# A change to a kernel

A Trainium2 kernel in raw Bass. Each change is traced through the code before it is run; then its result is given, and at the end why.

## The inputs

The reference program's inputs, by name, type and shape:

~~~text
r_dense_t: float32 [512, 256]
ids: int32 [512, 26]
tbl_0: float32 [1000, 64]
tbl_1: float32 [125000, 64]
tbl_2: float32 [1000, 64]
tbl_3: float32 [12500, 64]
tbl_4: float32 [12500, 64]
tbl_5: float32 [12500, 64]
tbl_6: float32 [1000, 64]
tbl_7: float32 [12500, 64]
tbl_8: float32 [1000, 64]
tbl_9: float32 [1250, 64]
tbl_10: float32 [125000, 64]
tbl_11: float32 [1250, 64]
tbl_12: float32 [1250, 64]
tbl_13: float32 [1000, 64]
tbl_14: float32 [1000, 64]
tbl_15: float32 [1250, 64]
tbl_16: float32 [1000, 64]
tbl_17: float32 [1250, 64]
tbl_18: float32 [125000, 64]
tbl_19: float32 [1000, 64]
tbl_20: float32 [1250, 64]
tbl_21: float32 [1000, 64]
tbl_22: float32 [12500, 64]
tbl_23: float32 [1000, 64]
tbl_24: float32 [1000, 64]
tbl_25: float32 [1000, 64]
W_top1: float32 [768, 512]
b_top1: float32 [512]
W_top2: float32 [512, 256]
b_top2: float32 [256]
W_top3: float32 [256, 1]
L0_rec_Wd: float32 [128, 256]
L0_rec_gd: float32 [128]
L0_rec_bd: float32 [128]
L0_rec_Ws: float32 [128, 64]
L0_rec_gs: float32 [128]
L0_rec_bs: float32 [128]
L0_rec_Wsi: float32 [32, 26]
L0_rec_gsi: float32 [32]
L0_rec_bsi: float32 [32]
L0_rec_Wl: float32 [512, 528]
L0_rec_gl: float32 [512]
L0_rec_bl: float32 [512]
~~~

## The kernel

This version passes the check below. Parts that the changes do not touch are left out, as marked.

~~~python
from contextlib import ExitStack
import numpy as np
import concourse.bass as bass
from concourse import mybir
ALU = mybir.AluOpType
ACT = mybir.ActivationFunctionType
AX = mybir.AxisListType
F32 = mybir.dt.float32
I32 = mybir.dt.int32
P = 128
VOCAB = [1000, 125000, 1000, 12500, 12500, 12500, 1000, 12500, 1000, 1250, 125000, 1250, 1250, 1000,
         1000, 1250, 1000, 1250, 125000, 1000, 1250, 1000, 12500, 1000, 1000, 1000]
NF = len(VOCAB)
D = 64
EW = 128
PR = 32
B = 512
CHUNKS = B // P
HALF = P // 2
TILES = HALF * NF // P
QUARTERS = 4
QB = HALF // QUARTERS
SLOTS = CHUNKS * QUARTERS
SPAN = 6
MAXD = 512
USED = 384
DENSE = 256
H1 = 512
# ... lines 29 to 32 left out
KU = USED // P
KD = DENSE // P
EPS = 1e-5
def pair_pieces():
    pieces, at = [], 0
    for band in (0, 1, 3, 2):
        pair, end = BAND * BAND * band, PR * BAND
        while pair < end:
            number = min(end - pair, P - at % P)
# ... lines 42 to 45 left out
PIECES = pair_pieces()
KZ = PIECES[-1][0] + 1
# ... lines 48 to 54 left out
def mix_parts(q):
    parts = []
    for t in range(TILES):
        lo = max(q * QB, first_sample(t))
        hi = min((q + 1) * QB, (P * (t + 1) - 1) // NF + 1)
        if lo < hi:
            parts.append((t, lo - first_sample(t), lo - q * QB, hi - lo))
    return parts
PACK = {}
for _name, _width in (("eye", P), ("ws", EW), ("wsi", PR), ("gs", 1), ("gd", 1), ("bd", 1),
                      ("gl", USED // P), ("bl", USED // P), ("b1", H1 // P), ("b2", H2 // P), ("w3", H2 // P)):
    _at = max([end for _, end in PACK.values()], default=0)
    PACK[_name] = (_at, _at + _width)
PACKED = max(end for _, end in PACK.values())
PAIR_PACK = {}
for _name, _width in (("gsi_p", KZ), ("gsi_c", KZ), ("bsi_p", KZ), ("bsi_c", KZ), ("gsi_m", 1), ("is_p", KZ * MOMENTS),
                      ("is_c", KZ * MOMENTS)):
    _at = max([end for _, end in PAIR_PACK.values()], default=0)
    PAIR_PACK[_name] = (_at, _at + _width)
PAIR_COLUMNS = max(end for _, end in PAIR_PACK.values())
def tower(nc, table, ids, offs, small, row_w, owner, dense_t, wd_t, pairs, wl, w1, w2, z_dram, s_dram, out):
    with ExitStack() as ctx:
        def sb(name, shape, dt=F32):
            return ctx.enter_context(nc.sbuf_tensor(name, shape, dt))
        def psum(name, shape):
            return ctx.enter_context(nc.psum_tensor(name, shape, F32))
        def sem(name):
            return ctx.enter_context(nc.semaphore(name))
        turn_ps = psum("turn_ps", [P, 512])
        quad_ps = psum("quad_ps", [P, 512])
        mix_ps = psum("mix_ps", [P, 512])
        dots_ps = psum("dots_ps", [P, 512])
# ... lines 87 to 94 stand in the diff
        h1_ps = [quad_ps[:], mix_ps[:], proj_ps[:, 0, :], proj_ps[:, 1, :]]
        h2_ps = [o_ps[:], dots_ps[:]]
        h2_last_ps = o_turn_ps
# ... lines 98 to 108 left out
        f_sb = sb("f_sb", [P, 2, 2, 512])
        y_sq = sb("y_sq", [P, 2 * QB, PR])
        var_p = sb("var_p", [P, 2 * QB])
        std_p = sb("std_p", [P, 2 * QB])
        rstd_p = sb("rstd_p", [P, 2 * QB])
        feats = sb("feats", [P, 2, 2 * QB, PR + 2])
        z_mine = sb("z_mine", [P, CHUNKS, PR + 1, PR])
        moments = sb("moments", [MOMENTS, CHUNKS, 4, PR])
        z_pairs = sb("z_pairs", [P, KZ, 4, PR])
        moment_cols = sb("moment_cols", [MOMENTS, P])
        z_last = sb("z_last", [P, KZ, 4, PR])
        moment_last = sb("moment_last", [MOMENTS, P])
        small_sb = sb("small_sb", [P, PACKED])
        eye_sb, ws_sb, wsi_sb, gs_sb, gd_sb, bd_sb, gl_sb, bl_sb, b1_sb, b2_sb, w3_sb = (
# ... lines 123 to 126 left out
        wl_bias = sb("wl_bias", [P, KZ])
        pick_p = sb("pick_p", [P, KZ, MOMENTS])
        pick_c = sb("pick_c", [P, KZ, MOMENTS])
        pick = sb("pick", [P, KZ, MOMENTS])
        one_w = sb("one_w", [P, KZ])
# ... lines 132 to 146 left out
        proj_w = sb("proj_w", [P, EW])
# ... lines 148 to 153 left out
        x_rstd = sb("x_rstd", [P, B])
        x_unit = sb("x_unit", [P, B])
        x_sb = sb("x_sb", [P, B])
# ... lines 157 to 164 stand in the diff
        o_std = sb("o_std", [P, 1])
        o_rstd = sb("o_rstd", [P, 1])
        o_unit = sb("o_unit", [P, USED])
        o_sb = sb("o_sb", [P, KU, B])
        h1_dense = sb("h1_dense", [P, H1 // P, B])
        h1_sb = sb("h1_sb", [P, H1 // P, B])
        h2_sb = sb("h2_sb", [P, H2 // P, B])
        y_out = sb("y_out", [P, CHUNKS])
        ids_in, small_in, mixw_in, dense_in = sem("ids_in"), sem("small_in"), sem("mixw_in"), sem("dense_in")
        w1_in, wl_in, w2_in, out_done = sem("w1_in"), sem("wl_in"), sem("w2_in"), sem("out_done")
        pairs_in, w1_dense_in = sem("pairs_in"), sem("w1_dense_in")
        gathered = [[sem(f"gathered{chunk}_{q}") for q in range(QUARTERS)] for chunk in range(CHUNKS)]
        rows_ready = sem("rows_ready")
        consts = sem("consts")
        prep_dve, prep_pe, prep_act = sem("prep_dve"), sem("prep_pe"), sem("prep_act")
        turned, cols_ready, quad_done, var_ready, std_ready, unit_ready = (
            sem(n) for n in ("turned", "cols_ready", "quad_done", "var_ready", "std_ready", "unit_ready"))
        mixed, f_ready, projected, sq_ready, ssq_ready, stdp_ready = (
            sem(n) for n in ("mixed", "f_ready", "projected", "sq_ready", "ssq_ready", "stdp_ready"))
        y_ready, x_placed, dotted, z_saved, z_moved, z_last_moved = (
            sem(n) for n in ("y_ready", "x_placed", "dotted", "z_saved", "z_moved", "z_last_moved"))
        chain = sem("chain")
        prod_done, rstdn_done, rstdp_done = (sem(n) for n in ("prod_done", "rstdn_done", "rstdp_done"))
        xsum_done, xsum_saved, pick_ready, moment_done, moment_saved, moment_ready = (
            sem(n) for n in ("xsum_done", "xsum_saved", "pick_ready", "moment_done", "moment_saved", "moment_ready"))
        o_done, osq_done, ovar_done, ostd_done, orstd_done, o_scaled, o_turned, o_saved, x_ready, moments_ready = (
# ... lines 191 to 225 stand in the diff
            sp.dma_start(offs_sb[:], offs).then_inc(ids_in, 16)
            sp.dma_start(small_sb[:], small).then_inc(small_in, 16)
            sp.dma_start(wd_sb[:], wd_t).then_inc(dense_in, 16)
            sp.dma_start(dense_sb[:], dense_t).then_inc(dense_in, 16)
            sp.dma_start(w1_sb[:, KU:KU + KD, :], w1[:, KU:KU + KD, :]).then_inc(w1_dense_in, 16)
# ... lines 231 to 234 left out
            sp.dma_start(w1_sb[:, 0:KU, :], w1[:, 0:KU, :]).then_inc(w1_in, 16)
            for q in range(1, QUARTERS):
                sp.wait_ge(gathered[0][q], 32 * tiles_of(q)[1])
                begin, end = (q - 1) * KZ // 3, q * KZ // 3
                sp.dma_start(wl_sb[:, begin:end, :], wl[:, begin:end, :]).then_inc(wl_in, 16)
            sp.dma_start(w2_sb[:], w2).then_inc(w2_in, 16)
            def write_z(chunk):
                sp.wait_ge(z_saved, chunk * QUARTERS + QUARTERS)
                mine = z_mine[:, bass.ds(chunk, 1), :, :]
                sp.dma_start(z_dram[bass.ds(chunk, 1), :, :, :].rearrange("s b p n -> p (s b) n"),
                             mine[:, :, 1:PR + 1, :].rearrange("p s (b c) g -> p (s b) (c g)", b=BANDS)).then_inc(z_out, 16)
                sp.dma_start(s_dram[bass.ds(chunk, 1), :, :].rearrange("s p g -> p (s g)"),
                             mine[:, :, 0, :].rearrange("p s g -> p (s g)")).then_inc(z_out, 16)
                sp.wait_ge(z_out, chunk * 32 + 32)
            def read_z(chunk, pairs_on_rows, semaphore):
                for t, row, band, pair, number in PIECES:
                    sp.dma_start(pairs_on_rows[row:row + number, t, :, :],
                                 z_dram[bass.ds(chunk, 1), band, :, :].rearrange(
                                     "s (k p) (c g) -> (s p c) k g", k=4, g=PR)[pair:pair + number, :, :]
                                 ).then_inc(semaphore, 16)
                sp.dma_start(moments[0:PR, bass.ds(chunk, 1), :, :].rearrange("p s k g -> p (s k) g"),
                             s_dram[bass.ds(chunk, 1), :, :].rearrange("s (k p) g -> p (s k) g", k=4)
# ... lines 257 to 270 left out
        def _(pool):
            pool.memset(ones[:], 1.0).then_inc(consts, 1)
            pool.memset(eps[:], EPS).then_inc(consts, 1)
            pool.memset(gram[:], 0.0).then_inc(consts, 1)
# ... lines 275 to 282 stand in the diff
                            col = (chunk * TILES + t) * 2 + ab
                            pool.indirect_dma_start(
                                out=e_rows[:, chunk, t, D * ab:D * (ab + 1)], out_offset=None, in_=table,
                                in_offset=bass.IndirectOffsetOnAxis(ap=rows_sb[:, col:col + 1], axis=0),
                            ).then_inc(gathered[chunk][q], 16)
        @block.tensor
        def _(pe):
# ... lines 290 to 293 left out
            pe.transpose(turn_ps[:, 0:D], ws_c[:], eye_sb[0:D, 0:D]).then_inc(prep_pe, 1)
            pe.wait_ge(prep_act, 2)
            pe.matmul(mix_ps[:, 0:D], ws_rows[:].rearrange("p a d -> p (a d)"), ws_rows[:, 0, :], start=True,
                      stop=True).then_inc(prep_pe, 1)
            pe.wait_ge(prep_act, 3)
            pe.transpose(dots_ps[0:D, 0:EW], ws_grows[:], eye_sb).then_inc(prep_pe, 1)
            pe.wait_ge(dense_in, 32)
            pe.wait_ge(prep_dve, 3)
            for j in range(KD):
# ... lines 303 to 308 stand in the diff
                mm.then_inc(dense_done, 1)
            pe.wait_ge(w1_dense_in, 16)
# ... lines 311 to 347 stand in the diff
                    mm = pe.matmul(mix_ps[:, PR * at:PR * (at + number)], e_unit[:, t, :],
# ... lines 349 to 365 stand in the diff
                for g in range(2 * QB // 4):
                    for k in range(4):
                        f = feats[:, q % 2, 4 * g + k, :]
# ... lines 369 to 383 stand in the diff
                if is_last(chunk):
                    pairs_on_rows, moments_on_rows, bank = z_last, moment_last, o_last_ps
                    pe.wait_ge(z_last_moved, MOVES)
                    pe.wait_ge(cols_ready, SLOTS)
                else:
                    pairs_on_rows, moments_on_rows, bank = z_pairs, moment_cols, o_ps
                    pe.wait_ge(z_moved, chunk * MOVES + MOVES)
                    wait(pe, o_scaled, chunk)
                for c in part:
                    if c < KZ:
                        pe.matmul(bank[:], pairs_on_rows[:, c, :, :].rearrange("p k g -> p (k g)"), wl_sb[:, c, :],
                                  start=(c == 0), stop=False)
                    else:
                        pe.wait_ge(moments_ready, chunk + 1)
                        pe.matmul(bank[:], moments_on_rows[:], moment_w[:], start=False, stop=True).then_inc(o_done, 1)
# ... lines 399 to 432 stand in the diff
                    for j in range(H2 // P):
                        to = (h2_last_ps[:, P * j:P * (j + 1)] if turn else h2_ps[j][:, P * first:P * (first + number)])
                        mm = pe.matmul(to, w2_sb[:, c, P * j:P * (j + 1)],
                                       h1_sb[:, c, P * first:P * (first + number)],
                                       start=(c == 0 and not (turn and j)),
                                       stop=(c == H1 // P - 1), skip_group_check=True)
                        if c == H1 // P - 1:
                            mm.then_inc(h2_done, 1)
            def top_3(first, number, turn):
                pe.wait_ge(h2_ready, H2 // P * (turn + 1))
                for chunk in range(first, first + number):
                    for c in range(H2 // P):
# ... lines 445 to 458 stand in the diff
        @block.scalar
        def _(act):
            act.wait_ge(consts, 5)
# ... lines 462 to 464 left out
            for half in range(2):
                for ab in range(2):
                    last = act.copy(f_sb[D:P, half, ab, :].rearrange("p (b q) -> p b q", q=PR),
                                    quad_ps[D:P, 0:PR].unsqueeze(1).to_broadcast([P - D, QB, PR]))
            last.then_inc(prep_act, 1)
            act.wait_ge(prep_pe, 2)
            act.copy(ws_rows[:], turn_ps[:, 0:D].unsqueeze(1).to_broadcast([P, 2, D])).then_inc(prep_act, 1)
            act.activation(ws_grows[:], turn_ps[:, 0:D], ACT.Copy, scale=gs_sb[:, 0:1]).then_inc(prep_act, 1)
            act.wait_ge(prep_pe, 3)
            act.copy(gram[0:D, 0:D], mix_ps[0:D, 0:D])
            act.copy(gram[D:P, D:P], mix_ps[D:P, 0:D]).then_inc(prep_act, 1)
            act.wait_ge(prep_pe, 4)
            act.copy(proj_w[D:D + 1, :], ws_sb[D:D + 1, :])
            act.copy(proj_w[0:D, :], dots_ps[0:D, 0:EW]).then_inc(prep_act, 1)
            act.wait_ge(prep_pe, 5)
# ... lines 480 to 517 stand in the diff
                for ab in range(2):
# ... lines 519 to 526 stand in the diff
                         dots_ps[:, 0:(PR + 1) * n].rearrange("p (g c) -> p c g", c=PR + 1)).then_inc(z_saved, 1)
            def save_xsum():
                act.wait_ge(xsum_done, 1)
                act.copy(moments[PR:PR + 1, :, :, :].rearrange("p s k g -> p (s k g)"),
                         xsum_ps[PR:PR + 1, :]).then_inc(xsum_saved, 1)
            def save_moment_w():
                act.wait_ge(moment_done, 1)
                act.activation(moment_w[:], moment_ps, ACT.Copy, scale=gsi_m[0:MOMENTS, :]).then_inc(moment_saved, 1)
            def gain_wl(first, number):
                act.wait_ge(wl_mean_ready, 1)
                act.wait_ge(moment_done, 1)
# ... lines 538 to 548 stand in the diff
                else:
                    act.wait_ge(z_moved, chunk * MOVES + MOVES)
                    wait(act, o_done, chunk)
                act.copy((moment_last if is_last(chunk) else moment_cols)[:],
                         moments[:, bass.ds(chunk, 1), :, :].rearrange("p s k g -> p (s k g)")
                         ).then_inc(moments_ready, 1)
            def square_o(chunk):
                act.wait_ge(o_done, chunk + 1)
                act.activation(o_sq[:], (o_last_ps if is_last(chunk) else o_ps)[:], ACT.Square).then_inc(osq_done, 1)
            def root_o(chunk):
                act.wait_ge(ovar_done, chunk + 1)
                act.activation(o_std[:], o_var[:], ACT.Sqrt, bias=eps[:, 0:1], scale=1.0 / MAXD).then_inc(ostd_done, 1)
            def scale_o(chunk):
                act.wait_ge(orstd_done, chunk + 1)
# ... lines 563 to 592 stand in the diff
            save_o(CHUNKS - 1)
            relu_1(CHUNKS - 1, 1, 1)
# ... lines 595 to 597 left out
            act.copy(y_out[:], y_ps).then_inc(y_done, 1)
        @block.vector
        def _(dve):
# ... lines 601 to 605 left out
            def centre(out, in_, mean, width):
                link(dve.tensor_reduce(mean, in_, AX.X, ALU.add))
                link(dve.tensor_scalar(mean, mean, 1.0 / width, None, ALU.mult))
                return dve.tensor_tensor(out, in_, mean.unsqueeze(2).to_broadcast(list(in_.shape)), ALU.subtract)
            dve.wait_ge(ids_in, 32)
            dve.tensor_tensor(rows_sb[:], ids_sb[:], offs_sb[:], ALU.add).then_inc(rows_ready, 1)
# ... lines 612 to 621 left out
            dve.tensor_tensor(mixw_sb[:], row_w_sb[:].unsqueeze(2).to_broadcast(wide),
                              owner_sb[:].unsqueeze(3).to_broadcast(wide), ALU.mult).then_inc(prep_dve, 1)
            dve.wait_ge(prep_act, 7)
# ... lines 625 to 641 stand in the diff
                dve.tensor_tensor(e_prod[:, 0:2 * nt, :].rearrange("p a d -> p (a d)"), quad_ps[:, 0:P * nt],
# ... lines 643 to 650 stand in the diff
                dve.wait_ge(rstdp_done, s + 1)
                wait(dve, dotted, s - 1)
                for ab in range(2):
                    dve.tensor_tensor(feats[:, q % 2, QB * ab:QB * (ab + 1), 2:PR + 2],
# ... lines 655 to 663 stand in the diff
                wait(dve, mixed, s - QUARTERS + 1 + (q < QUARTERS - 1))
                dve.tensor_tensor(e_unit[:, t0:t0 + nt, :].rearrange("p t (a d) -> p (t a) d", d=D),
# ... lines 666 to 674 stand in the diff
                                  ALU.add).then_inc(wl_summed, 1)
                if first + number == KZ:
                    dve.wait_ge(wl_summed, 2)
                    link(dve.tensor_scalar(wl_mean[:], wl_mean[:], -1.0 / MAXD, None, ALU.mult))
                    dve.tensor_tensor(wl_bias[:], wl_mean[:], wl_gain[:], ALU.mult).then_inc(wl_mean_ready, 1)
            def choose_moments():
                dve.wait_ge(pairs_in, 16)
                shape = [P, KZ, MOMENTS]
                link(dve.tensor_tensor(pick_p[:], is_p.rearrange("p (k m) -> p k m", m=MOMENTS),
                                       bsi_c.unsqueeze(2).to_broadcast(shape), ALU.mult))
                link(dve.tensor_tensor(pick_c[:], is_c.rearrange("p (k m) -> p k m", m=MOMENTS),
                                       bsi_p.unsqueeze(2).to_broadcast(shape), ALU.mult))
                link(dve.tensor_tensor(pick[:], pick_p[:], pick_c[:], ALU.add))
                link(dve.tensor_tensor(one_w[:], bsi_p, bsi_c, ALU.mult))
                dve.tensor_scalar(pick[:, :, MOMENTS - 1], one_w[:], float(EW), None, ALU.mult).then_inc(pick_ready, 1)
                link(dve.tensor_tensor(wl_gain[:], gsi_p, gsi_c, ALU.mult))
            def centre_moment_w():
                dve.wait_ge(moment_saved, 1)
                link(dve.tensor_reduce(moment_mean[:], moment_w[:], AX.X, ALU.add))
                link(dve.tensor_scalar(moment_mean[:], moment_mean[:], 1.0 / MAXD, None, ALU.mult))
                dve.tensor_scalar(moment_w[:], moment_w[:], moment_mean[:, 0:1], None,
                                  ALU.subtract).then_inc(moment_ready, 1)
            def variance_o(chunk):
                dve.wait_ge(osq_done, chunk + 1)
                dve.tensor_reduce(o_var[:], o_sq[:], AX.X, ALU.add).then_inc(ovar_done, 1)
# ... lines 700 to 720 stand in the diff
    from concourse.bass_utils import run_bass_kernel_spmd
    a = {k: np.asarray(v) for k, v in inputs.items()}
# ... lines 723 to 726 left out
    order = np.arange(B).reshape(CHUNKS, 2, QUARTERS, QB // 4, 4).transpose(0, 4, 2, 1, 3).reshape(-1)
# ... lines 728 to 737 left out
    put("gl", columns(a["L0_rec_gl"][:USED]))
    put("bl", columns(a["L0_rec_bl"][:USED]))
# ... lines 740 to 748 left out
    first = np.array([first_sample(t) for t in range(TILES)])[:, None]
    owner = ((sample - first)[:, :, None] == np.arange(SPAN)).astype(np.float32).transpose(1, 0, 2)
    p_of, c_of = np.zeros((P, KZ), int), np.zeros((P, KZ), int)
    for t, row, band, pair, number in PIECES:
# ... lines 753 to 793 left out
~~~

## The check

Each version is built for the chip and then run in the instruction-level simulator with its race detector on. The run must end, and the outputs must be finite and agree with the reference within bounds. A version can fail by a data race, a semaphore race, a deadlock, NaN or inf, wrong values, a read of memory that it has not written, or a refusal by the build. The simulator fills memory that was never written with NaN and refuses most reads of bytes that still belong to an earlier tile.

## Change 1, to the kernel above

~~~diff
--- before.py
+++ after.py
@@ -87,8 +87,7 @@
         proj_ps = psum("proj_ps", [P, 2, 512])
         o_ps = psum("o_ps", [P, 512])
         o_turn_ps = psum("o_turn_ps", [P, 512])
-        dense_ps = [o_ps[:], o_turn_ps[:], dots_ps[:], mix_ps[:]]
-        bl_ps = o_turn_ps
+        dense_ps = [o_ps[:], o_turn_ps[:], o_ps[:], o_turn_ps[:]]
         xsum_ps = proj_ps[:, 1, :]
         moment_ps = o_ps[0:MOMENTS, :]
         o_last_ps = turn_ps
@@ -157,8 +156,6 @@
         wl_sb = sb("wl_sb", [P, KZ, MAXD])
         wl_mean = sb("wl_mean", [P, KZ])
         w1_sb = sb("w1_sb", [P, KU + KD, H1])
-        w1_g = sb("w1_g", [P, KU, H1])
-        b1_all = sb("b1_all", [P, H1 // P])
         w2_sb = sb("w2_sb", [P, H1 // P, H2])
         o_sq = sb("o_sq", [P, MAXD])
         o_var = sb("o_var", [P, 1])
@@ -191,35 +188,22 @@
             sem(n) for n in ("o_done", "osq_done", "ovar_done", "ostd_done", "orstd_done", "o_scaled", "o_turned",
                              "o_saved", "x_ready", "moments_ready"))
         wl_summed, z_out = sem("wl_summed"), sem("z_out")
-        bl_done, b1_ready, dense_done, dense_saved, wl_mean_ready, wl_ready, w1_ready, h1_summed = (
-            sem(n) for n in ("bl_done", "b1_ready", "dense_done", "dense_saved", "wl_mean_ready", "wl_ready",
-                             "w1_ready", "h1_summed"))
+        dense_done, dense_saved, wl_mean_ready, wl_ready, h1_summed, o_saved_dve = (
+            sem(n) for n in ("dense_done", "dense_saved", "wl_mean_ready", "wl_ready", "h1_summed", "o_saved_dve"))
         h1_done, h1_ready, h2_done, h2_ready, top_done, y_done = (
             sem(n) for n in ("h1_done", "h1_ready", "h2_done", "h2_ready", "top_done", "y_done"))
         block = ctx.enter_context(nc.Block())
-        def slots(stages, extra=()):
-            latest = max(late for late, _ in stages)
-            def slot(chunk, q, s):
-                for late, stage in stages:
-                    if 0 <= s - late < SLOTS:
-                        stage(chunk + (q - late) // QUARTERS, (q - late) % QUARTERS)
-                for after, work in extra:
-                    if s == after:
-                        work()
-            for s in range(SLOTS + latest):
-                slot(s // QUARTERS, s % QUARTERS, s)
+        def place(s):
+            return s // QUARTERS, s % QUARTERS
         def wait(eng, semaphore, count):
             if not isinstance(count, int) or count > 0:
                 eng.wait_ge(semaphore, count)
-        def with_last(stage):
-            def of_chunk(chunk, q):
-                if q == QUARTERS - 1:
-                    stage(chunk)
-            return of_chunk
         def is_last(chunk):
             return isinstance(chunk, int) and chunk == CHUNKS - 1
-        def in_loop(stage):
-            return with_last(lambda chunk: stage(chunk) if chunk < CHUNKS - 2 else None)
+        def o_turned_to(chunk, j):
+            if is_last(chunk) and j == KU - 1:
+                return h1_ps[H1 // P - 1][:, 0:P]
+            return o_turn_ps[:, P * j:P * (j + 1)]
         @block.sync
         def _(sp):
             sp.dma_start(ids_sb[:], ids).then_inc(ids_in, 16)
@@ -275,8 +259,14 @@
             pool.memset(proj_w[:], 0.0).then_inc(consts, 1)
             pool.memset(feats[:, :, :, 0], 1.0).then_inc(consts, 1)
             pool.wait_ge(rows_ready, 1)
+            def after_round(i):
+                if i >= 1:
+                    pool.wait_ge(dotted, i)
+                elif i == 0:
+                    pool.wait_ge(mixed, 1)
             for chunk in range(CHUNKS):
                 for q in range(QUARTERS):
+                    after_round(chunk * QUARTERS + q - 2)
                     t0, nt = tiles_of(q)
                     for t in range(t0, t0 + nt):
                         for ab in range(2):
@@ -303,6 +293,8 @@
                 mm = pe.matmul(proj_ps[:, 0, :], wd_c[:, j, :], dense_sb[:, j, :], start=(j == 0), stop=(j == KD - 1))
             mm.then_inc(prep_pe, 1)
             def top_dense(j):
+                if j >= 2:
+                    pe.wait_ge(dense_saved, j - 1)
                 for c in range(KD):
                     mm = pe.matmul(dense_ps[j], w1_sb[:, KU + c, P * j:P * (j + 1)], dense_sb[:, c, :],
                                    start=(c == 0), stop=(c == KD - 1))
@@ -311,37 +303,27 @@
             top_dense(0)
             pe.wait_ge(prep_act, 6)
             pe.matmul(proj_ps[:, 1, :], ones[:], x_sq[:], start=True, stop=True).then_inc(prep_pe, 1)
-            for j in range(1, H1 // P):
-                top_dense(j)
             def sum_x():
                 pe.wait_ge(x_ready, 1)
                 pe.matmul(xsum_ps, ones[:], x_sb[:], start=True, stop=True).then_inc(xsum_done, 1)
-                pe.wait_ge(dense_saved, H1 // P)
-            def top_bl():
-                pe.wait_ge(w1_in, 16)
-                for j in range(H1 // P):
-                    for c in range(KU):
-                        mm = pe.matmul(bl_ps[:, j:j + 1], w1_sb[:, c, P * j:P * (j + 1)], bl_sb[:, c:c + 1],
-                                       start=(c == 0), stop=(c == KU - 1))
-                mm.then_inc(bl_done, 1)
-                pe.wait_ge(xsum_saved, 1)
             def weigh_moments(first, number):
                 pe.wait_ge(wl_in, 16 * 3)
                 pe.wait_ge(pick_ready, 1)
+                pe.wait_ge(dense_saved, H1 // P)
                 for c in range(first, first + number):
                     mm = pe.matmul(moment_ps, pick[:, c, :], wl_sb[:, c, :], start=(c == 0), stop=(c == KZ - 1))
                 if first + number == KZ:
                     mm.then_inc(moment_done, 1)
-            def turn(chunk, q):
+            def turn(s):
+                chunk, q = place(s)
                 t0, nt = tiles_of(q)
-                s = chunk * QUARTERS + q
                 pe.wait_ge(gathered[chunk][q], 32 * nt)
                 wait(pe, cols_ready, s)
                 for t in range(nt):
                     mm = pe.transpose(turn_ps[:, P * t:P * (t + 1)], e_rows[:, chunk, t0 + t, :], eye_sb)
                 mm.then_inc(turned, 1)
-            def mix(chunk, q):
-                s = chunk * QUARTERS + q
+            def mix(s):
+                _, q = place(s)
                 pe.wait_ge(unit_ready, s + 1)
                 wait(pe, f_ready, 2 * s)
                 for n, (t, lo, at, number) in enumerate(mix_parts(q)):
@@ -349,17 +331,17 @@
                                    mixw_sb[:, t, lo:lo + number, :].rearrange("k b p -> k (b p)"),
                                    start=(n == 0), stop=(n == len(mix_parts(q)) - 1), skip_group_check=True)
                 mm.then_inc(mixed, 1)
-            def quad(chunk, q):
+            def quad(s):
+                _, q = place(s)
                 _, nt = tiles_of(q)
-                s = chunk * QUARTERS + q
                 pe.wait_ge(cols_ready, s + 1)
                 wait(pe, var_ready, s)
                 for t in range(nt):
                     mm = pe.matmul(quad_ps[:, P * t:P * (t + 1)], e_cols[:, q % 2, P * t:P * (t + 1)], gram[:],
                                    start=True, stop=True)
                 mm.then_inc(quad_done, 1)
-            def dots(chunk, q):
-                s = chunk * QUARTERS + q
+            def dots(s):
+                _, q = place(s)
                 pe.wait_ge(y_ready, 2 * s + 2)
                 pe.wait_ge(x_placed, s + 1)
                 wait(pe, z_saved, s)
@@ -369,15 +351,12 @@
                         mm = pe.matmul(dots_ps[PR * k:PR * (k + 1), (PR + 1) * g:(PR + 1) * (g + 1)], f[:, 2:PR + 2],
                                        f[:, 0:PR + 1], start=True, stop=True)
                 mm.then_inc(dotted, 1)
-            def project(chunk, q):
-                s = chunk * QUARTERS + q
-                for ab in range(2):
-                    wait(pe, y_ready, 2 * s - 1 + ab)
-                    pe.wait_ge(f_ready, 2 * s + ab + 1)
-                    pe.matmul(proj_ps[:, ab, :], proj_w[:], f_sb[:, q % 2, ab, :], start=True,
-                              stop=True).then_inc(projected, 1)
-                if isinstance(s, int) and s == SLOTS - 2:
-                    top_1_early()
+            def project(s, ab):
+                _, q = place(s)
+                wait(pe, y_ready, 2 * s - 1 + ab)
+                pe.wait_ge(f_ready, 2 * s + ab + 1)
+                pe.matmul(proj_ps[:, ab, :], proj_w[:], f_sb[:, q % 2, ab, :], start=True,
+                          stop=True).then_inc(projected, 1)
             def linear(chunk, part=range(KZ + 1)):
                 pe.wait_ge(wl_ready, KZ)
                 pe.wait_ge(moment_ready, 1)
@@ -399,34 +378,65 @@
             def turn_o(chunk):
                 pe.wait_ge(o_scaled, chunk + 1)
                 wait(pe, o_saved, chunk)
+                if is_last(chunk):
+                    pe.wait_ge(h1_summed, H1 // P)
                 for j in range(KU):
-                    mm = pe.transpose(o_turn_ps[:, P * j:P * (j + 1)], o_unit[:, P * j:P * (j + 1)], eye_sb)
+                    mm = pe.transpose(o_turned_to(chunk, j), o_unit[:, P * j:P * (j + 1)], eye_sb)
                 mm.then_inc(o_turned, 1)
             def top_1(j, first, number):
                 for c in range(KU):
-                    mm = pe.matmul(h1_ps[j][:, P * first:P * (first + number)], w1_g[:, c, P * j:P * (j + 1)],
+                    mm = pe.matmul(h1_ps[j][:, P * first:P * (first + number)], w1_sb[:, c, P * j:P * (j + 1)],
                                    o_sb[:, c, P * first:P * (first + number)], start=(c == 0), stop=(c == KU - 1))
                 return mm
-            def top_1_early():
-                pe.wait_ge(w1_ready, 1)
-                pe.wait_ge(o_saved, CHUNKS - 2)
-                pe.wait_ge(var_ready, SLOTS)
-                top_1(0, 0, CHUNKS - 2)
-            slots([(3, project), (1, quad), (0, turn), (2, mix), (4, dots), (8, in_loop(turn_o)), (7, in_loop(linear))],
-                  extra=[(1, sum_x), (1, top_bl), (3, lambda: weigh_moments(0, 3)),
-                         (4, lambda: weigh_moments(3, KZ - 3)), (SLOTS + 2, lambda: linear(CHUNKS - 2, range(0, 3)))])
-            pe.wait_ge(w1_ready, 1)
-            pe.wait_ge(w2_in, 16)
+            def rows_round(i):
+                turn(i)
+                if i >= 1:
+                    project(i - 1, 0)
+                quad(i)
+                if i >= 1:
+                    project(i - 1, 1)
+            for i in range(SLOTS - 1):
+                if i == 1:
+                    pe.wait_ge(xsum_saved, 1)
+                rows_round(i)
+                mix(i)
+                if i == 0:
+                    sum_x()
+                if i < 3:
+                    top_dense(i + 1)
+                if i == 3:
+                    weigh_moments(0, 3)
+                if i == 4:
+                    weigh_moments(3, KZ - 3)
+                if i in (6, 10):
+                    linear(i // 4 - 1, range(0, 3))
+                if i in (7, 11):
+                    linear(i // 4 - 1, range(3, KZ + 1))
+                if i in (8, 12):
+                    turn_o(i // 4 - 2)
+                if i == SLOTS - 2:
+                    linear(CHUNKS - 2, range(0, 4))
+                if i >= 1:
+                    dots(i - 1)
+            last = SLOTS - 1
+            rows_round(last)
+            linear(CHUNKS - 2, range(4, KZ + 1))
+            mix(last)
+            dots(last - 1)
+            project(last, 0)
+            project(last, 1)
+            pe.wait_ge(w1_in, 16)
             pe.wait_ge(o_saved, CHUNKS - 2)
-            linear(CHUNKS - 2, range(3, KZ + 1))
-            for j in range(1, H1 // P - 1):
-                top_1(j, 0, CHUNKS - 2)
+            pe.wait_ge(var_ready, SLOTS)
+            top_1(0, 0, CHUNKS - 2)
             turn_o(CHUNKS - 2)
-            top_1(H1 // P - 1, 0, CHUNKS - 2)
+            top_1(1, 0, CHUNKS - 2)
+            dots(last)
             pe.wait_ge(o_saved, CHUNKS - 1)
-            for j in range(H1 // P):
+            for j in range(2):
                 top_1(j, CHUNKS - 2, 1).then_inc(h1_done, 1)
-            linear(CHUNKS - 1)
+            for j in range(2, H1 // P):
+                top_1(j, 0, CHUNKS - 1).then_inc(h1_done, 1)
             def top_2(first, number, turn, part=range(H1 // P)):
                 for c in part:
                     pe.wait_ge(h1_ready, H1 // P * turn + c + 1)
@@ -445,14 +455,17 @@
                         mm = pe.matmul(y_ps[:, chunk:chunk + 1], h2_sb[:, c, P * chunk:P * (chunk + 1)], w3_sb[:, c:c + 1],
                                        start=(c == 0), stop=(c == H2 // P - 1))
                 return mm
+            pe.wait_ge(w2_in, 16)
             pe.wait_ge(z_saved, SLOTS)
             top_2(0, CHUNKS - 1, 0, range(0, 2))
+            linear(CHUNKS - 1)
+            top_2(0, CHUNKS - 1, 0, range(2, 3))
             turn_o(CHUNKS - 1)
-            top_2(0, CHUNKS - 1, 0, range(2, 3))
+            top_2(0, CHUNKS - 1, 0, range(3, 4))
             pe.wait_ge(o_saved, CHUNKS)
+            pe.wait_ge(o_saved_dve, 1)
             for j in range(H1 // P):
                 top_1(j, CHUNKS - 1, 1).then_inc(h1_done, 1)
-            top_2(0, CHUNKS - 1, 0, range(3, 4))
             top_2(CHUNKS - 1, 1, 1)
             top_3(0, CHUNKS - 1, 0)
             top_3(CHUNKS - 1, 1, 1).then_inc(top_done, 1)
@@ -480,38 +493,35 @@
             act.activation(x_sq[:], proj_ps[:, 0, :], ACT.Square).then_inc(prep_act, 1)
             act.wait_ge(prep_pe, 6)
             act.activation(x_std[:], proj_ps[:, 1, :], ACT.Sqrt, bias=eps[:, 0:1], scale=1.0 / EW).then_inc(prep_act, 1)
-            for j in range(H1 // P):
+            def save_dense(j):
                 act.wait_ge(dense_done, j + 1)
                 act.copy(h1_dense[:, j, :], dense_ps[j]).then_inc(dense_saved, 1)
-            def square(chunk, q):
-                s = chunk * QUARTERS + q
-                wait(act, ssq_ready, s)
-                for ab in range(2):
-                    act.wait_ge(projected, 2 * s + ab + 1)
-                    act.activation(y_sq[:, QB * ab:QB * (ab + 1), :].rearrange("p b q -> p (b q)"),
-                                   proj_ps[:, ab, :], ACT.Square).then_inc(sq_ready, 1)
-            def save_cols(chunk, q):
+            save_dense(0)
+            def square(s, ab):
+                wait(act, ssq_ready, 2 * (s - 1) + ab + 1)
+                act.wait_ge(projected, 2 * s + ab + 1)
+                act.activation(y_sq[:, QB * ab:QB * (ab + 1), :].rearrange("p b q -> p (b q)"),
+                               proj_ps[:, ab, :], ACT.Square).then_inc(sq_ready, 1)
+            def save_cols(s):
+                _, q = place(s)
                 _, nt = tiles_of(q)
-                s = chunk * QUARTERS + q
                 act.wait_ge(turned, s + 1)
                 wait(act, quad_done, s - 1)
                 act.copy(e_cols[:, q % 2, 0:P * nt], turn_ps[:, 0:P * nt]).then_inc(cols_ready, 1)
-            def save_f(chunk, q):
-                s = chunk * QUARTERS + q
+            def save_f(s):
+                _, q = place(s)
                 act.wait_ge(mixed, s + 1)
                 wait(act, projected, 2 * s - 2)
                 for ab in range(2):
                     act.copy(f_sb[0:D, q % 2, ab, :], mix_ps[D * ab:D * (ab + 1), :]).then_inc(f_ready, 1)
-            def root_n(chunk, q):
-                s = chunk * QUARTERS + q
+            def root_n(s):
                 act.wait_ge(var_ready, s + 1)
                 act.activation(std_n[:], var_n[:], ACT.Sqrt, bias=eps[:, 0:1], scale=1.0 / EW).then_inc(std_ready, 1)
-            def root_p(chunk, q):
-                s = chunk * QUARTERS + q
-                act.wait_ge(ssq_ready, s + 1)
+            def root_p(s):
+                act.wait_ge(ssq_ready, 2 * s + 2)
                 act.activation(std_p[:], var_p[:], ACT.Sqrt, bias=eps[:, 0:1], scale=1.0 / PR).then_inc(stdp_ready, 1)
-            def place_x(chunk, q):
-                s = chunk * QUARTERS + q
+            def place_x(s):
+                chunk, q = place(s)
                 act.wait_ge(x_ready, 1)
                 wait(act, dotted, s - 1)
                 x = x_sb[:].rearrange("p (s k q a i) -> p s k q a i", s=CHUNKS, k=4, q=QUARTERS, a=2)
@@ -519,8 +529,8 @@
                     src = x[:, bass.ds(chunk, 1), :, q, ab, :].rearrange("p s k i -> p (s i) k")
                     last = act.copy(feats[:, q % 2, QB * ab:QB * (ab + 1), 1].rearrange("p (i k) -> p i k", k=4), src)
                 last.then_inc(x_placed, 1)
-            def save_z(chunk, q):
-                s = chunk * QUARTERS + q
+            def save_z(s):
+                chunk, q = place(s)
                 act.wait_ge(dotted, s + 1)
                 n = 2 * QB // 4
                 act.copy(z_mine[:, bass.ds(chunk, 1), :, n * q:n * (q + 1)].rearrange("p s c g -> p (s c) g"),
@@ -538,11 +548,6 @@
                 for c in range(first, first + number):
                     act.activation(wl_sb[:, c, :], wl_sb[:, c, :], ACT.Identity, bias=wl_bias[:, c:c + 1],
                                    scale=wl_gain[:, c:c + 1]).then_inc(wl_ready, 1)
-            def gain_w1():
-                act.wait_ge(w1_in, 16)
-                for c in range(KU):
-                    last = act.activation(w1_g[:, c, :], w1_sb[:, c, :], ACT.Copy, scale=gl_sb[:, c:c + 1])
-                last.then_inc(w1_ready, 1)
             def take_moments(chunk):
                 if is_last(chunk):
                     act.wait_ge(z_last_moved, MOVES)
@@ -563,30 +568,71 @@
                 act.activation(o_unit[:], (o_last_ps if is_last(chunk) else o_ps)[:, 0:USED], ACT.Copy, scale=o_rstd[:, 0:1]).then_inc(o_scaled, 1)
             def save_o(chunk):
                 act.wait_ge(o_turned, chunk + 1)
-                act.copy(o_sb[:, :, :].rearrange("p j (s b) -> p j s b", b=P)[:, :, bass.ds(chunk, 1), :],
-                         o_turn_ps[:, 0:USED].rearrange("p (j s b) -> p j s b", s=1, b=P)).then_inc(o_saved, 1)
-            slots([(8, in_loop(square_o)), (2, root_n), (3, square), (3, root_p), (8, in_loop(root_o)),
-                        (8, in_loop(scale_o)), (0, save_cols), (3, place_x), (2, save_f), (4, save_z), (8, in_loop(save_o)),
-                        (6, with_last(lambda chunk: None if is_last(chunk) else take_moments(chunk)))],
-                  extra=[(1, save_xsum), (2, gain_w1), (5, save_moment_w), (5, lambda: gain_wl(0, 1)),
-                         (6, lambda: gain_wl(1, 2)), (7, lambda: gain_wl(3, KZ - 3))])
+                for j in range(KU - 1 if is_last(chunk) else KU):
+                    last_copy = act.activation(o_sb[:, j, P * chunk:P * (chunk + 1)], o_turned_to(chunk, j),
+                                               ACT.Identity, bias=bl_sb[:, j:j + 1], scale=gl_sb[:, j:j + 1])
+                last_copy.then_inc(o_saved, 1)
+            for i in range(SLOTS - 1):
+                save_cols(i)
+                if i >= 1:
+                    square(i - 1, 0)
+                root_n(i)
+                if i >= 1:
+                    square(i - 1, 1)
+                    place_x(i - 1)
+                    root_p(i - 1)
+                if i in (8, 12):
+                    square_o(i // 4 - 2)
+                    root_o(i // 4 - 2)
+                save_f(i)
+                if i in (8, 12):
+                    scale_o(i // 4 - 2)
+                if i == 0:
+                    save_xsum()
+                if i < 3:
+                    save_dense(i + 1)
+                if i == 4:
+                    save_moment_w()
+                    gain_wl(0, 1)
+                if i == 5:
+                    gain_wl(1, KZ - 1)
+                if i in (6, 10, 14):
+                    take_moments((i - 6) // 4)
+                if i in (8, 12):
+                    save_o(i // 4 - 2)
+                if i >= 1:
+                    save_z(i - 1)
+            last = SLOTS - 1
+            save_cols(last)
+            square(last - 1, 0)
+            root_n(last)
+            square(last - 1, 1)
+            place_x(last - 1)
+            root_p(last - 1)
+            save_f(last)
+            square_o(CHUNKS - 2)
+            save_z(last - 1)
+            place_x(last)
+            square(last, 0)
+            square(last, 1)
+            root_o(CHUNKS - 2)
+            scale_o(CHUNKS - 2)
+            root_p(last)
+            save_o(CHUNKS - 2)
+            save_z(last)
             def relu_1(first, number, turn):
                 for j in range(H1 // P):
                     act.wait_ge(h1_summed, H1 // P * turn + j + 1)
                     at = slice(P * first, P * (first + number))
                     act.activation(h1_sb[:, j, at], h1_dense[:, j, at], ACT.Relu,
-                                   bias=b1_all[:, j:j + 1]).then_inc(h1_ready, 1)
+                                   bias=b1_sb[:, j:j + 1]).then_inc(h1_ready, 1)
             def relu_2(first, number, turn):
                 for j in range(H2 // P):
                     act.wait_ge(h2_done, H2 // P * 2 if turn else j + 1)
                     at = slice(P * first, P * (first + number))
                     act.activation(h2_sb[:, j, at], h2_last_ps[:, P * j:P * (j + 1)] if turn else h2_ps[j][:, at], ACT.Relu, bias=b2_sb[:, j:j + 1]).then_inc(h2_ready, 1)
-            square_o(CHUNKS - 2)
-            root_o(CHUNKS - 2)
-            scale_o(CHUNKS - 2)
-            save_o(CHUNKS - 2)
+            relu_1(0, CHUNKS - 1, 0)
             take_moments(CHUNKS - 1)
-            relu_1(0, CHUNKS - 1, 0)
             square_o(CHUNKS - 1)
             root_o(CHUNKS - 1)
             scale_o(CHUNKS - 1)
@@ -625,17 +671,14 @@
             link(dve.reciprocal(x_rstd[:], x_std[:]))
             link(dve.tensor_tensor(x_unit[:], proj_ps[:, 0, :], x_rstd[:], ALU.mult))
             dve.tensor_scalar(x_sb[:], x_unit[:], gd_sb[:, 0:1], bd_sb[:, 0:1], ALU.mult, ALU.add).then_inc(x_ready, 1)
-            def variance_p(chunk, q):
-                s = chunk * QUARTERS + q
+            def variance_p(s, ab):
                 wait(dve, stdp_ready, s)
-                for ab in range(2):
-                    dve.wait_ge(sq_ready, 2 * s + ab + 1)
-                    last = dve.tensor_reduce(var_p[:, QB * ab:QB * (ab + 1)], y_sq[:, QB * ab:QB * (ab + 1), :], AX.X,
-                                             ALU.add)
-                last.then_inc(ssq_ready, 1)
-            def variance_n(chunk, q):
+                dve.wait_ge(sq_ready, 2 * s + ab + 1)
+                dve.tensor_reduce(var_p[:, QB * ab:QB * (ab + 1)], y_sq[:, QB * ab:QB * (ab + 1), :], AX.X,
+                                  ALU.add).then_inc(ssq_ready, 1)
+            def variance_n(s):
+                chunk, q = place(s)
                 t0, nt = tiles_of(q)
-                s = chunk * QUARTERS + q
                 dve.wait_ge(quad_done, s + 1)
                 wait(dve, std_ready, s)
                 dve.wait_ge(gathered[chunk][q], 32 * nt)
@@ -643,8 +686,8 @@
                                   e_rows[:, chunk, t0:t0 + nt, :].rearrange("p t d -> p (t d)"), ALU.mult).then_inc(prod_done, 1)
                 dve.wait_ge(prod_done, s + 1)
                 dve.tensor_reduce(var_n[:, 0:2 * nt], e_prod[:, 0:2 * nt, :], AX.X, ALU.add).then_inc(var_ready, 1)
-            def norm_p(chunk, q):
-                s = chunk * QUARTERS + q
+            def norm_p(s):
+                _, q = place(s)
                 wide = [P, QB, PR]
                 dve.wait_ge(stdp_ready, s + 1)
                 dve.reciprocal(rstd_p[:], std_p[:]).then_inc(rstdp_done, 1)
@@ -655,9 +698,9 @@
                                       proj_ps[:, ab, :].rearrange("p (b q) -> p b q", q=PR),
                                       rstd_p[:, QB * ab:QB * (ab + 1)].unsqueeze(2).to_broadcast(wide),
                                       ALU.mult).then_inc(y_ready, 1)
-            def norm_n(chunk, q):
+            def norm_n(s):
+                chunk, q = place(s)
                 t0, nt = tiles_of(q)
-                s = chunk * QUARTERS + q
                 dve.wait_ge(std_ready, s + 1)
                 dve.reciprocal(rstd_n[:], std_n[:]).then_inc(rstdn_done, 1)
                 dve.wait_ge(rstdn_done, s + 1)
@@ -666,9 +709,6 @@
                                   e_rows[:, chunk, t0:t0 + nt, :].rearrange("p t (a d) -> p (t a) d", d=D),
                                   rstd_n[:, 0:2 * nt].unsqueeze(2).to_broadcast([P, 2 * nt, D]),
                                   ALU.mult).then_inc(unit_ready, 1)
-            def sum_b1():
-                dve.wait_ge(bl_done, 1)
-                dve.tensor_tensor(b1_all[:], bl_ps[:, 0:H1 // P], b1_sb, ALU.add).then_inc(b1_ready, 1)
             def mean_wl(first, number):
                 dve.wait_ge(wl_in, 16 * 3)
                 dve.tensor_reduce(wl_mean[:, first:first + number], wl_sb[:, first:first + number, :], AX.X,
@@ -700,21 +740,51 @@
             def invert_o(chunk):
                 dve.wait_ge(ostd_done, chunk + 1)
                 dve.reciprocal(o_rstd[:], o_std[:]).then_inc(orstd_done, 1)
-            slots([(2, norm_n), (8, in_loop(variance_o)), (3, variance_p), (8, in_loop(invert_o)), (3, norm_p),
-                        (1, variance_n)],
-                  extra=[(1, choose_moments), (1, sum_b1), (3, lambda: mean_wl(0, 3)), (4, lambda: mean_wl(3, KZ - 3)),
-                         (5, centre_moment_w)])
+            def save_o(chunk):
+                j = KU - 1
+                dve.wait_ge(o_turned, chunk + 1)
+                dve.tensor_scalar(o_sb[:, j, P * chunk:P * (chunk + 1)], o_turned_to(chunk, j),
+                                  gl_sb[:, j:j + 1], bl_sb[:, j:j + 1], ALU.mult, ALU.add).then_inc(o_saved_dve, 1)
+            for i in range(SLOTS - 1):
+                variance_n(i)
+                if i >= 1:
+                    variance_p(i - 1, 0)
+                norm_n(i)
+                if i >= 1:
+                    variance_p(i - 1, 1)
+                    norm_p(i - 1)
+                if i in (8, 12):
+                    variance_o(i // 4 - 2)
+                    invert_o(i // 4 - 2)
+                if i == 1:
+                    choose_moments()
+                if i == 2:
+                    mean_wl(0, 3)
+                if i == 3:
+                    mean_wl(3, KZ - 3)
+                if i == 4:
+                    centre_moment_w()
+            last = SLOTS - 1
+            variance_n(last)
+            variance_p(last - 1, 0)
+            norm_n(last)
+            variance_p(last - 1, 1)
+            norm_p(last - 1)
+            variance_o(CHUNKS - 2)
+            variance_p(last, 0)
+            variance_p(last, 1)
+            invert_o(CHUNKS - 2)
+            norm_p(last)
             def add_dense(first, number, turn):
                 for j in range(H1 // P):
                     dve.wait_ge(h1_done, H1 // P * turn + j + 1)
                     at = slice(P * first, P * (first + number))
                     dve.tensor_tensor(h1_dense[:, j, at], h1_ps[j][:, at], h1_dense[:, j, at],
                                       ALU.add).then_inc(h1_summed, 1)
-            variance_o(CHUNKS - 2)
-            invert_o(CHUNKS - 2)
             add_dense(0, CHUNKS - 1, 0)
             variance_o(CHUNKS - 1)
             invert_o(CHUNKS - 1)
+            save_o(CHUNKS - 1)
             add_dense(CHUNKS - 1, 1, 1)
 def kernel(**inputs):
     import concourse.bacc as bacc
~~~

### Trace

1. The hunks in order.
   - `dense_ps` now alternates `o_ps`, `o_turn_ps`. `bl_ps`, `w1_g` and `b1_all` go.
   - Semaphores `bl_done`, `b1_ready` and `w1_ready` go and `o_saved_dve` comes. `slots` is replaced by `place(s)` and explicit loops. `o_turned_to` sends the last chunk's j=2 to `h1_ps[3][:, 0:P]`, which is `proj_ps[:, 1, 0:128]`.
   - Pool gains `after_round` waits on `mixed` and `dotted`.
   - PE: `top_dense` waits on `dense_saved`, `project` is split by `ab`, the rounds are reordered, and `top_1` reads `w1_sb`.
   - ACT: `save_dense`, `square`, `save_o` (gain and bias per column) and the order change. `relu_1` takes `b1_sb`.
   - DVE: `variance_p` is split, `save_o` is new, and the order changes.

2. Dense banks. `top_dense(0)` writes o_ps and (1) writes o_turn_ps. (2) reuses o_ps after `dense_saved` >= 1, and (3) reuses o_turn_ps after >= 2. ACT saves 0 before its loop, then 1, 2, 3 in rounds 0, 1, 2, and PE produces them in rounds 0, 1, 2. `weigh_moments` writes o_ps after `dense_saved` >= 4, in round 3. The first `turn_o` is in round 8, later on the same PE. Both banks are covered.

3. The removed wait in `sum_x` used to guard dots_ps and mix_ps, which no longer hold dense sums. `sum_x` writes proj bank 1 after `x_ready`, which follows `x_std` and the DVE read of proj bank 0. PE waits `xsum_saved` 1 before round 1, whose `project(0, 0)` is the next writer of proj_ps. Closed.

4. Do Pool's waits make a cycle? Gather k calls `after_round(k-2)`: k=2 needs `mixed` 1, k=3 needs `dotted` 1, k=15 needs `dotted` 13. `dots(0)` ends PE round 1, and `dots(12)` ends round 13. PE first needs slot 3 in round 3. DVE stops in round 2 in `mean_wl` for `wl_in` 48, which needs `gathered[0][3]`, hence `dotted` 1. That needs `norm_p(0)` from DVE round 1 and `place_x(0)` from ACT round 1, both earlier. No cycle.

5. Steady round i=8.
   - PE: turn(8), project(7,0), quad(8), project(7,1), mix(8), turn_o(0), dots(7).
   - ACT: save_cols(8), square(7,0), root_n(8), square(7,1), place_x(7), root_p(7), square_o(0), root_o(0), save_f(8), scale_o(0), save_o(0), save_z(7).
   - DVE: variance_n(8), variance_p(7,0), norm_n(8), variance_p(7,1), norm_p(7), variance_o(0), invert_o(0).
   - `root_o` needs DVE past norm_p(7), which needs root_p(7), already issued. turn_o(0) follows mix(8), and save_f(8) precedes scale_o(0), so mix and scale do not wait on each other. It flows.

6. Halved counts. `variance_p(s, ab)` brings `ssq_ready` to 2s+ab+1. `square(s, ab)` waits 2(s-1)+ab+1, exactly the reader of its half of `y_sq`. `root_p(s)` waits 2s+2. `variance_p` waits `stdp_ready` s before overwriting `var_p`. For s=15 the values are 29, 30 and 32. `project(s, ab)` waits `y_ready` 2s-1+ab, the last read of that proj bank. The counts agree.

7. Other two-deep buffers. `save_cols(s)` waits `quad_done` s-1, the reader two slots back. `save_f(s)` waits `projected` 2s-2, likewise. `norm_p` and `place_x` wait `dotted` s-1. `save_z` is met by `dots` waiting `z_saved` s. For e_unit, `norm_n` waits for mix(s-3) except in the last quarter, and mix(i) still follows norm_n(i) through `unit_ready`.

8. Moments and wl. `choose_moments` is in DVE round 1, mean_wl in rounds 2 and 3, and the weigh parts in PE rounds 3 and 4. ACT `save_moment_w` and `gain_wl(0,1)` in round 4 wait `moment_done` and `wl_mean_ready`, then `gain_wl(1, KZ-1)` runs in round 5. `linear(0)` in round 6 waits `wl_ready` KZ and `moment_ready`. The in-place scaling of wl_sb follows both of its readers. ACT takes moments 0, 1, 2 in rounds 6, 10, 14, ahead of the final parts in round 7, round 11 and after rows_round(15). SP's z guards are partly left out.

9. Tail, chunk 2. `linear(2, range(0,4))` waits `o_scaled` 2, done in ACT round 12. The rest precedes mix(15), so ACT's square_o(2) after save_f(15) can proceed. DVE issues variance_o(2), both variance_p(15), then invert_o(2). ACT issues both square(15) before root_o(2) and scale_o(2), so the orders fit. PE turn_o(2) waits `o_scaled` 3 and dots(15) waits `y_ready` 32, reached by root_p(15), which ACT issues before save_o(2).

10. Bank reuse by `top_1`. quad_ps: `var_ready` 16. mix_ps: project(15,1) had `f_ready` 32. proj banks: j=2, 3 come after dots(15), which waits `y_ready` 32, and that follows both squares. The Trainium skill's PSUM page says a starting matmul clears bits for the whole bank in the quadrants it writes, not data. In quad_ps the closed 0:256 group keeps its data while columns 256:384 start, so add_dense reads good values.

11. Does the chunk-3 transpose destroy h1 sums? `turn_o(3)` writes proj bank 1 after `h1_summed` 4, so DVE has consumed columns 0:384. DVE `save_o(3)` reads after `o_turned` 4, and PE waits `o_saved` 4 and `o_saved_dve` 1 before `top_1(3, 3, 1)` enters that bank. ACT reads only j=0, 1 from o_turn_ps, a different bank. Each semaphore has one incrementing engine.

12. Tail order. PE `top_2` c=0, 1 needs `h1_ready` 2, and ACT issues relu_1 before take_moments(3), while linear(3) needs `moments_ready` 4. c=2 needs 3, then turn_o(3) needs `o_scaled` 4, and c=3 needs 4. DVE runs add_dense, variance_o(3), invert_o(3), save_o(3), add_dense. h2_ps: o_ps is free by `o_scaled` 3 and dots_ps by `z_saved` 16. h2_last_ps follows `o_saved` 4. It ends.

13. Values and operands. Before, gl multiplied w1 and bl went through w1 into b1_all. Now o_sb holds unit*gl+bl, multiplied by plain w1 with b1 added in relu: the same sum. Rows of the transpose are features, and gl_sb column j matches w1's chunk j. PE waits `w1_in` before top_1. ACT Identity and DVE tensor_scalar with fp32 [P,1] operands read PSUM and write SBUF, which the PSUM page allows. h1_dense reaches DVE ordered through PE's `dense_saved` 4 wait. SBUF use shrinks.

14. Weighing. No fault emerged. The riskiest new access is the transpose into `proj_ps[:, 1, 0:128]`, closed by `pe.wait_ge(h1_summed, H1 // P)` and `pe.wait_ge(o_saved_dve, 1)`. Remaining doubt lies in the left-out SP waits. The forecast is a pass.

Verdict before the run: it passes the check (chance of passing: 87 in 100).

### Result

The version passed the check. It also gave the right result on a Trainium2 chip.

## Why change 1 passed

A near version failed with a data race:

~~~text
PsumBankConflict: PSUM bank conflict (core 0): Activation READ(o_turn_ps) and the earlier DVE READ(o_turn_ps) both use PSUM bank 7, partitions 0-31, and nothing orders them: the earlier instruction is DVE instruction #111 and engine Activation is only synchronized with DVE instructions through #110.
[cut]
~~~

From that version to this one (the hunks that bear on the fault; 2 others are left out):

~~~diff
--- before.py
+++ after.py
@@ -201,4 +201,8 @@
         def is_last(chunk):
             return isinstance(chunk, int) and chunk == CHUNKS - 1
+        def o_turned_to(chunk, j):
+            if is_last(chunk) and j == KU - 1:
+                return h1_ps[H1 // P - 1][:, 0:P]
+            return o_turn_ps[:, P * j:P * (j + 1)]
         @block.sync
         def _(sp):
@@ -375,7 +379,8 @@
                 pe.wait_ge(o_scaled, chunk + 1)
                 wait(pe, o_saved, chunk)
-                wait(pe, o_saved_dve, chunk)
+                if is_last(chunk):
+                    pe.wait_ge(h1_summed, H1 // P)
                 for j in range(KU):
-                    mm = pe.transpose(o_turn_ps[:, P * j:P * (j + 1)], o_unit[:, P * j:P * (j + 1)], eye_sb)
+                    mm = pe.transpose(o_turned_to(chunk, j), o_unit[:, P * j:P * (j + 1)], eye_sb)
                 mm.then_inc(o_turned, 1)
             def top_1(j, first, number):
@@ -461,5 +464,5 @@
             top_2(0, CHUNKS - 1, 0, range(3, 4))
             pe.wait_ge(o_saved, CHUNKS)
-            pe.wait_ge(o_saved_dve, CHUNKS)
+            pe.wait_ge(o_saved_dve, 1)
             for j in range(H1 // P):
                 top_1(j, CHUNKS - 1, 1).then_inc(h1_done, 1)
@@ -566,6 +569,6 @@
             def save_o(chunk):
                 act.wait_ge(o_turned, chunk + 1)
-                for j in range(2):
-                    last_copy = act.activation(o_sb[:, j, P * chunk:P * (chunk + 1)], o_turn_ps[:, P * j:P * (j + 1)],
+                for j in range(KU - 1 if is_last(chunk) else KU):
+                    last_copy = act.activation(o_sb[:, j, P * chunk:P * (chunk + 1)], o_turned_to(chunk, j),
                                                ACT.Identity, bias=bl_sb[:, j:j + 1], scale=gl_sb[:, j:j + 1])
                 last_copy.then_inc(o_saved, 1)
@@ -741,5 +744,5 @@
                 j = KU - 1
                 dve.wait_ge(o_turned, chunk + 1)
-                dve.tensor_scalar(o_sb[:, j, P * chunk:P * (chunk + 1)], o_turn_ps[:, P * j:P * (j + 1)],
+                dve.tensor_scalar(o_sb[:, j, P * chunk:P * (chunk + 1)], o_turned_to(chunk, j),
                                   gl_sb[:, j:j + 1], bl_sb[:, j:j + 1], ALU.mult, ALU.add).then_inc(o_saved_dve, 1)
             for i in range(SLOTS - 1):
@@ -754,5 +757,4 @@
                     variance_o(i // 4 - 2)
                     invert_o(i // 4 - 2)
-                    save_o(i // 4 - 2)
                 if i == 1:
                     choose_moments()
@@ -774,5 +776,4 @@
             invert_o(CHUNKS - 2)
             norm_p(last)
-            save_o(CHUNKS - 2)
             def add_dense(first, number, turn):
                 for j in range(H1 // P):
~~~

The easiest break is two engines reading transposed blocks of o in the same bank. ACT's and DVE's `save_o` both wait only on `o_turned`, so nothing orders their reads against each other. In the near version both read `o_turn_ps`: ACT j=0, 1 and DVE j=2. The message names these reads in bank 7, partitions 0-31. It does not give the chunk; chunk 0 is likely.

Here ACT copies all three blocks of chunks 0 to 2 (`range(KU - 1 if is_last(chunk) else KU)`), and DVE's calls for them are gone. For chunk 3, `o_turned_to` puts j=2 in `h1_ps[H1 // P - 1][:, 0:P]`, which is `proj_ps[:, 1, 0:128]`. The two engines then read different banks.

That bank still held first-layer sums, so `pe.wait_ge(h1_summed, H1 // P)` holds the transposes until DVE has added all four. `pe.wait_ge(o_saved_dve, 1)` holds `top_1(3, 3, 1)` until DVE has read the block.

The rule is in the message and in the Trainium skill's PSUM page: two engines in one bank and quadrant must be ordered, even when both read and their columns differ. The page measured such ACT and DVE reads colliding on trn2; the near version on a chip is not run.

The trace in hindsight. The forecast was right. Step 11 decided it: it gave ACT j=0, 1 in `o_turn_ps` and DVE the block in proj bank 1, named them different banks, and closed the reuse with `h1_summed` 4 and `o_saved_dve` 1. Step 11 treats only chunk 3; that chunks 0 to 2 have ACT as sole reader follows from `save_o`, but no step says so. Steps 8 and 14 leaned on SP waits that are left out. The passing run settles that doubt for the simulator, and the chip's right result shows no hang or wrong value there.

To carry over. When the copy-out of one PSUM tile is split between ACT and DVE, check that their reads are ordered or lie in different banks or quadrants, since disjoint columns do not help. If a block moves to a borrowed bank, check for a wait on that bank's last reader before the write and on the block's reader before the next write.
